# A change to a kernel

A Trainium2 kernel in raw Bass. Each change is traced through the code before it is run; then its result is given, and at the end why.

## The inputs

The reference program's inputs, by name, type and shape:

~~~text
x: float32 [32, 512, 512]
ctx_1024: float32 [32, 512, 512]
itok_SxS2_0_2016: int32 [512, 512]
L0_xattn_igate_w: float32 [8, 1536]
L0_xattn_igate_b: float32 [8]
L0_xattn_fgate_w: float32 [8, 1536]
L0_xattn_fgate_b: float32 [8]
L0_xattn_rpe: float32 [2017, 512]
L0_xattn_ln_w: float32 [512]
L0_xattn_ln_b: float32 [512]
L0_ffn_base_w: float32 [512, 512]
L0_ffn_base_b: float32 [512]
L0_ffn_gate_w: float32 [10, 512]
L0_ffn_lora_A: float32 [8, 16, 512]
L0_ffn_lora_B: float32 [8, 512, 16]
~~~

## The kernel

This version passes the check below. Parts that the changes do not touch are left out, as marked.

~~~python
from contextlib import ExitStack
import concourse.bass as bass
from concourse import mybir
P = 128
F32 = mybir.dt.float32
I32 = mybir.dt.int32
U32 = mybir.dt.uint32
ALU = mybir.AluOpType
ACT = mybir.ActivationFunctionType
AX_X = mybir.AxisListType.X
BANK = 512
LN_EPS = 1e-5
NORM_EPS = 1e-6
ROUTE_SCALING = 2.0
class Stage:
    BEFORE = 3
    def __init__(self, sem, steps):
        self.sem, self.steps = sem, list(steps)
# ... lines 19 to 27 left out
    def done(self, rnd, name, back=0):
        return rnd * self.n + ((self.BEFORE - back) * self.n + self.number[name])
    def at(self, rnd, name, back=0):
        return self.sem, self.done(rnd, name, back)
    def inc(self, name):
        return self.sem, self.step(name)
class Line:
    def __init__(self, sem, steps):
        self.sem, self.steps = sem, list(steps)
        self.number = {s: n + 1 for n, s in enumerate(self.steps)}
        self.taken = 0
    def inc(self, name):
        assert self.steps[self.taken] == name, (name, self.steps[self.taken])
        self.taken += 1
        return self.sem, 1
    def at(self, name):
        return self.sem, self.number[name]
class TwoRounds:
    def __init__(self, early, late):
        self.early, self.late = early, late
    def part(self, name):
# ... lines 49 to 52 left out
    def at(self, rnd, name, back=0):
        return self.part(name).at(rnd, name, back)
    def inc(self, name):
        return self.part(name).inc(name)
# ... lines 57 to 59 left out
def build(nc, x, ctxt, hops, igate_w, igate_b, fgate_w, fgate_b, rpe, ln_w, ln_b,
          base_w, base_b, gate_w, lora_A, lora_B, out):
    B, S, DIM = x.shape
    NH = igate_w.shape[0]
    DH = DIM // NH
    KT = DIM // P
    ST = S // P
    E_ALL = gate_w.shape[0]
    E, RANK = lora_A.shape[0], lora_A.shape[1]
    ER = E * RANK
    HPT = P // DH
    assert HPT == 2 and ER == P and B * HPT * 2 == P and ST == 4 and KT == 4
    VG = P // B
    SEG_GROUPS = P // VG
    GROUPS = S // VG
    QUARTERS = 4
    X_BUFS = 3
    DIAG = P // QUARTERS
    ROW_SETS = 6
    BODIES = SEG_GROUPS // QUARTERS
    FG = 32
    GR = FG + NH
    GW = P // KT
    Q_OFF = {3: 0, 0: 512, 2: 640, 1: 1024}
    CAUSAL = P * ST * (ST + 1) // 2
    BLOCKS = [[(0, 0), (0, 1), (0, 2), (0, 3)], [(1, 1), (1, 2), (1, 3), (3, 3)], [(2, 2), (2, 3)]]
    RUNS = [[(0, 0, 4 * P)], [(1, 0, 3 * P), (3, 3 * P, P)], [(2, 0, 2 * P)]]
    WIDTH = [4 * P, 4 * P, 2 * P]
    UNITS = len(BLOCKS) * (NH // HPT)
    DECAYS = 4
    DOUBLES = UNITS // 2
# ... lines 91 to 96 stand in the diff
        psum = ctx.enter_context(nc.psum_tensor("psum", [P, 8 * BANK], F32))
        ARENA = 51900
        arena = ctx.enter_context(nc.sbuf_tensor("arena", [P, ARENA], F32))
        top = [0]
        def place(n):
            top[0] += n
            assert top[0] <= ARENA, top[0]
            return arena[:, top[0] - n:top[0]]
        def bank(n, width=BANK):
            return psum[:, n * BANK:n * BANK + width]
        ident = place(P)
        base_wT = place(KT * DIM).rearrange("p (k o) -> p k o", k=KT)
        route_wT = place(KT * (ER + E_ALL)).rearrange("p (k o) -> p k o", k=KT)
        lora_bT = place(DIM)
        gate_qT = place(KT * GW).rearrange("p (k g) -> p k g", k=KT)
        gate_cT = place(KT * GW).rearrange("p (k g) -> p k g", k=KT)
        ln_w1 = place(DIM)
        ln_b_all = place(DIM)
        base_b_all = place(DIM)
        one = place(1)
        eps_col = place(1)
        experts = place(E_ALL)
# ... lines 119 to 138 left out
        lora_b_raw = place(KT * ER).rearrange("p (t e r) -> p t e r", t=KT, e=E)
# ... lines 140 to 150 left out
        top_pair = [place(HPT * S) for _ in range(2)]
        hop_in = [place(HPT * CAUSAL).rearrange("p (e c) -> p e c", e=HPT) for _ in range(2)]
        decay = [place(HPT * 4 * P).rearrange("p (e c) -> p e c", e=HPT) for _ in range(DECAYS)]
        attT = place(S)
        att = [place(ST * DIM).rearrange("p (t h c) -> p t h c", t=ST, h=NH) for _ in range(2)]
        att_sq = place(ST * HPT * VC).rearrange("p (t e c) -> p t e c", t=ST, e=HPT)
# ... lines 157 to 173 left out
        route = place(64)
# ... lines 175 to 205 left out
        for two in TWO_TILES:
            for first in range(2):
                for k in range(BODIES):
                    GROUP += [(two[(c + first) % 2], c, partner(k) if c % 2 else k) for c in quarters]
# ... lines 210 to 226 left out
        LIST_ORDER = [s for two in TWO_TILES for s in two]
# ... lines 228 to 263 left out
        def evacuated_by(step, part):
            return step[0] == "prod" or turned_number[step] % 2 == part
        def turn_bank(step):
            return bank(TURN_BANKS[turned_number[step] % len(TURN_BANKS)])
# ... lines 268 to 279 left out
        pairs = range(NH // HPT)
# ... lines 281 to 288 left out
        dve_p = Stage(sem("dve_p"), [(n, t) for t in (0, 1) for n in ("stats", "mean")] + [("norm", 0), ("norm", 1)] +
# ... lines 290 to 292 left out
                      ["two", "half", "zi", "cum", "a", "cmax", "maxlog"])
        pe_p = Stage(sem("pe_p"), [("c", t) for t in (0, 1, 3, 2)] + [("x", t) for t in tiles] + ["gates", "stats"])
        act_p = Stage(sem("act_p"), [(n, t) for t in (0, 1) for n in ("ln", "rstd")] +
                      [("c", 0), ("c", 1), ("ln", 2), ("rstd", 2), ("c", 3), ("c", 2), ("x", 0), ("x", 1),
                       ("ln", 3), ("rstd", 3), ("x", 2), ("x", 3), "gctx", "abs", "relu", "exp", "ln", "floor", "stats"])
        pool_p = Stage(sem("pool_p"), [("center", t) for t in tiles])
        hop_loaded = [sem(f"hop_loaded{i}") for i in range(2)]
        pe_a_steps = []
        for d in range(DOUBLES):
            pe_a_steps += [("score", 2 * d), ("score", 2 * d + 1), ("value", 2 * d), ("value", 2 * d + 1)]
        pe_a = Stage(sem("pe_a"), pe_a_steps)
        dve_a = Stage(sem("dve_a"), [("mul", u) for u in units])
        act_a = Stage(sem("act_a"), [("exp", u) for u in units])
        pool_a = Stage(sem("pool_a"), [("mask", u) for u in units])
        act_o = Stage(sem("act_o"), [(n, p) for p in pairs for n in ("turned", "copy", "square")])
        pe_o = Stage(sem("pe_o"), [("back", p) for p in pairs])
        dve_o = Stage(sem("dve_o"), [(n, p) for p in pairs for n in ("sum", "sq_sum")] +
                      ["pos", "den", "eps", "square", "var", "last", "sum_sq", "var_all"])
        act_n = Stage(sem("act_n"), ["head_ln", "head_rs"])
        xr_loaded = [sem(f"xr_loaded{i}") for i in range(2)]
        out_stored = [sem(f"out_stored{i}") for i in range(2)]
        ROUTER = ["top", "where", "which", "second", "both", "pick", "guard", "rpick", "mix"]
        NORM = ["minus", "ln", "rstd", "shift", "norm"]
        LAYER = ["x1", "stats", "mean"]
# ... lines 317 to 329 stand in the diff
            if 3 <= d:
                act_f_steps[part].append(("exp", d - 3))
            if 2 <= d < DOUBLES:
                act_f_steps[part] += [(n, d - 2) for n in NORM]
            if 3 <= d:
                act_f_steps[part].append(("mixT", d - 3))
            if 2 <= d < DOUBLES:
                act_f_steps[part].append(("xT", d - 2))
            if d == 2:
                pe_f_steps[part].append(("turn", 0))
            if 3 <= d:
                pe_f_steps[part].append(("mix", d - 3))
            if 3 <= d < DOUBLES:
                pe_f_steps[part].append(("turn", d - 2))
            if 3 <= d:
                pe_f_steps[part].append(("base", d - 3))
            if 2 <= d < DOUBLES:
                pe_f_steps[part].append(("route", d - 2))
        dve_f = TwoRounds(*(Stage(sem(f"dve_f{i}"), dve_f_steps[i]) for i in range(2)))
        act_f = TwoRounds(*(Stage(sem(f"act_f{i}"), act_f_steps[i]) for i in range(2)))
        pe_f = TwoRounds(*(Stage(sem(f"pe_f{i}"), pe_f_steps[i]) for i in range(2)))
# ... lines 351 to 362 left out
        hop_load = [[d.rearrange("(e p b) v m -> p b v e m", b=B, e=HPT) for d in ds] for ds in hop_dram]
# ... lines 364 to 371 left out
        jobs.append(([lora_a_raw[:, k * P:(k + 1) * P] for k in range(KT)], P, ER, route_wT[:, :, 0:ER], 1.0, True))
        jobs.append(([gate_raw[0:E_ALL, k * P:(k + 1) * P] for k in range(KT)], E_ALL, E_ALL,
                     route_wT[:, :, ER:ER + E_ALL], 1.0, True))
# ... lines 375 to 406 left out
        def hop_copy(engine, copy, line, o, part):
# ... lines 408 to 410 left out
            if o[0] == "diag":
                at = P * s + DIAG * o[2]
                copy(rowsT[c % 2][:, :, :, at:at + DIAG],
                     turn_bank(o).rearrange("p (k v m) -> p v k m", k=KT, v=VG)).then_inc(*line.inc(o))
            elif o[0] == "pack":
# ... lines 416 to 421 left out
                last.then_inc(*line.inc(o))
            elif o[0] == "turn":
                copy(rowsT[c % 2][:, o[2], :, o[3] * P:(o[3] + 1) * P],
                     turn_bank(o).rearrange("p (k m) -> p k m", k=KT)).then_inc(*line.inc(o))
            else:
# ... lines 427 to 429 left out
                i = 1 - part
                width = hop_width(n)
                lo = (i * VG + v) * width
                copy(hop_out[out_of(n)][:, lo:lo + width], bank(3 + 2 * (v % 2) + i, width)).then_inc(*line.inc(o))
        @block.sync
        def _(sp):
# ... lines 436 to 443 left out
            sp.dma_start(gate_raw[0:E_ALL, :], gate_w[:, :]).then_inc(weights_loaded, 16)
# ... lines 445 to 504 left out
            def load_top(r, p):
# ... lines 506 to 508 left out
                two = slice(HPT * S * p, HPT * S * (p + 1))
                sp.dma_start(top_pair[p % 2], top_rows[r.b, two].partition_broadcast(P)).then_inc(top_loaded[p % 2], 16)
            def load_residual(r, t):
                sp.wait_ge(*dve_f.at(r.b, ("x1", (t - 2) % ST), 1 if t < 2 else 0))
# ... lines 513 to 516 left out
            def store_out(r, t):
                tile = r.b * ST + t
                sp.wait_ge(*dve_f.at(r.b, ("out", t)))
# ... lines 520 to 573 left out
        def _(pool):
# ... lines 575 to 580 left out
            nc.gpsimd.iota(experts.bitcast(I32), pattern=[[1, E_ALL]], base=0,
# ... lines 582 to 621 left out
            def run(rn, rp, ra, rf, rg):
                def mask_future(r, u):
                    pool.wait_ge(act_a.sem, act_a.done(r.b, ("exp", u)))
                    d = decay[u % DECAYS]
                    if u % 3 == 1:
                        for at in (0, 3 * P):
                            last = nc.gpsimd.affine_select(out=d[:, :, at:at + P], in_=d[:, :, at:at + P],
                                                           compare_op=ALU.is_ge, fill=0.0, base=0,
                                                           pattern=[[0, HPT], [1, P]], channel_multiplier=-1)
                    else:
                        last = nc.gpsimd.affine_select(out=d[:, :, 0:P], in_=d[:, :, 0:P], compare_op=ALU.is_ge,
                                                       fill=0.0, base=0, pattern=[[0, HPT], [1, P]],
                                                       channel_multiplier=-1)
                    last.then_inc(pool_a.sem, pool_a.step(("mask", u)))
                def with_bias(r, t):
                    pool.wait_ge(*dve_f.at(r.b, ("x1", t)))
                    pool.wait_ge(*dve_f.at(r.b, ("out", (t - 2) % ST), 1 if t < 2 else 0))
                    nc.gpsimd.tensor_tensor(x1_b[t % 2], x1[t % 2], base_b_all, ALU.add).then_inc(
                        *pool_f.inc(("x1_b", t)))
                def scale(r, t):
                    pool.wait_ge(xr_loaded[t % 2], r.b * 32 + 16 * (t // 2 + 1))
                    nc.gpsimd.tensor_tensor(x_res[t % 2], x_res[t % 2], ln_b_all, ALU.add).then_inc(
                        *pool_f.inc(("x_b", t)))
                    pool.wait_ge(act_n.sem, act_n.done(r.b, "head_rs"))
                    pool.wait_ge(dve_o.sem, dve_o.done(r.b, "last"))
                    pool.wait_ge(*dve_f.at(r.b, ("x1", (t - 1) % ST), 1 if t < 1 else 0))
                    nc.gpsimd.tensor_tensor(att_w, att[r.par][:, t, :, :],
                                            head_rs[:, t, :].unsqueeze(2).to_broadcast([P, NH, DH]),
                                            ALU.mult).then_inc(*pool_f.inc(("scale", t)))
                    pool.wait_ge(*pool_f.at(r.b, ("scale", t)))
                    flat = att_w.rearrange("p h d -> p (h d)")
                    nc.gpsimd.tensor_tensor(flat, flat, ln_w1, ALU.mult).then_inc(*pool_f.inc(("weight", t)))
                def center(t):
                    pool.wait_ge(dve_p.sem, dve_p.done(rp.b, ("vmean", t)))
                    pool.wait_ge(pe_a.sem, pe_a.done(rp.b, ("value", UNITS - 1), 2))
                    nc.gpsimd.tensor_tensor(values[rp.par][:, t, :, 0:VC],
                                            context[:, t, :].rearrange("p (h d) -> p h d", h=NH)[:, :, 0:VC],
                                            value_mean[t % 2].unsqueeze(2).to_broadcast([P, NH, VC]),
                                            ALU.add).then_inc(pool_p.sem, pool_p.step(("center", t)))
# ... lines 661 to 698 left out
        def _(act):
            def rstd(stage, rnd, ln, power, dst, variance, scale=1.0):
                nc.scalar.activation(dst, variance, ACT.Ln, bias=eps_col, scale=scale).then_inc(*stage.inc(ln))
                act.wait_ge(*stage.at(rnd, ln))
                nc.scalar.activation(dst, dst, ACT.Exp, scale=-0.5).then_inc(*stage.inc(power))
            nc.scalar.preload_act_table_set("natural_log_exp_and_others")
            act_q.start(act)
            for st in (act_p, act_a, act_o, act_n, act_f):
                st.start(act)
            for n in range(ST, len(jobs)):
                srcs, rows_in, cols, dst, scale, split = jobs[n]
                act.wait_ge(pe_setup, n + 1)
                src = bank(n % 8, len(srcs) * cols)
# ... lines 712 to 721 left out
            def turned(par, g):
                act.wait_ge(pe_q.sem, pe_q.done(g, "turn"))
                nc.scalar.copy(q_turned[par], bank(QUERY_BANK)).then_inc(act_q.sem, act_q.step("copy"))
# ... lines 725 to 743 left out
            def run(rn, rp, ra, rf, rg):
                def keys(t):
# ... lines 746 to 748 left out
                    nc.scalar.mul(kT[rp.par][:, :, t * P:(t + 1) * P],
                                  bank(C_BANK[t]).rearrange("p (k s) -> p k s", k=KT), K_SCALE).then_inc(
                        act_p.sem, act_p.step(("c", t)))
                def queries(t):
# ... lines 753 to 755 left out
                    nc.scalar.copy(qT[rp.par][:, :, t * P:(t + 1) * P],
                                   bank(X_BANK[t]).rearrange("p (k s) -> p k s", k=KT)).then_inc(
# ... lines 758 to 762 left out
                def unit_decay(r, u):
# ... lines 764 to 769 left out
                    for e in range(HPT):
                        h = HPT * p + e
# ... lines 772 to 776 left out
                def pair_turned(r, p):
                    act.wait_ge(pe_a.sem, pe_a.done(r.b, ("value", 3 * p + 2)))
                    act.wait_ge(pe_o.sem, pe_o.done(r.b, ("back", (p - 1) % 4), 1 if p < 1 else 0))
                    nc.scalar.copy(attT, bank(pair_bank(p))).then_inc(act_o.sem, act_o.step(("turned", p)))
                def pair_out(r, p):
                    got = bank(pair_bank(p)).rearrange("p (t e c) -> p t e c", t=ST, e=HPT)
                    act.wait_ge(pe_o.sem, pe_o.done(r.b, ("back", p)))
# ... lines 784 to 786 left out
                    nc.scalar.copy(att[r.par][:, :, HPT * p:HPT * (p + 1), :], got).then_inc(
                        act_o.sem, act_o.step(("copy", p)))
                    act.wait_ge(dve_o.sem, dve_o.done(r.b, ("sq_sum", (p - 1) % 4), 1 if p < 1 else 0))
                    nc.scalar.square(att_sq, got[:, :, :, 0:VC]).then_inc(act_o.sem, act_o.step(("square", p)))
# ... lines 791 to 797 left out
                def ffn_norm(r, t):
                    act.wait_ge(*dve_f.at(r.b, ("mean", t)))
                    nc.scalar.mul(f_stats[:, 8:9], f_stats[:, 6:7], -1.0).then_inc(*act_f.inc(("minus", t)))
                    rstd(act_f, r.b, ("ln", t), ("rstd", t), f_stats[:, 7:8], f_stats[:, 7:8])
                    act.wait_ge(*act_f.at(r.b, ("rstd", t)))
                    nc.scalar.mul(f_stats[:, 8:9], f_stats[:, 8:9], f_stats[:, 7:8]).then_inc(
                        *act_f.inc(("shift", t)))
                    act.wait_ge(*act_f.at(r.b, ("shift", t)))
                    act.wait_ge(*pe_f.at(r.b, ("turn", (t - 1) % ST), 1 if t < 1 else 0))
                    nc.scalar.activation(ffn_x, x1[t % 2], ACT.Identity, bias=f_stats[:, 8:9],
                                         scale=f_stats[:, 7:8]).then_inc(*act_f.inc(("norm", t)))
                def second_weight(r, t):
                    act.wait_ge(*dve_f.at(r.b, ("top", t)))
                    nc.scalar.activation(route[:, 2:3], route[:, 8:9], ACT.Exp, bias=route[:, 9:10],
                                         scale=-1.0).then_inc(*act_f.inc(("exp", t)))
                def mix_turned(r, t):
                    act.wait_ge(*pe_f.at(r.b, ("mix", t)))
                    act.wait_ge(*pe_f.at(r.b, ("base", (t - 1) % ST), 1 if t < 1 else 0))
                    nc.scalar.copy(mixT, bank(7)[:, MIX_AT:MIX_AT + P]).then_inc(*act_f.inc(("mixT", t)))
                def ffn_turned(r, t):
                    act.wait_ge(*pe_f.at(r.b, ("turn", t)))
                    act.wait_ge(*pe_f.at(r.b, ("base", (t - 2) % ST), 1 if t < 2 else 0))
                    nc.scalar.copy(ffn_xT[t % 2].rearrange("p k s -> p (k s)"), bank(7)).then_inc(
                        *act_f.inc(("xT", t)))
                def gate_context():
                    act.wait_ge(pe_p.sem, pe_p.done(rp.b, "gates"))
                    act.wait_ge(dve_p.sem, dve_p.done(rp.b, "a", 1))
                    nc.scalar.copy(g_ctx[0:2 * GW, :], bank(GATE_BANK)[2 * GW:4 * GW, :]).then_inc(
# ... lines 826 to 844 left out
                def gate_columns():
# ... lines 846 to 848 left out
                    nc.scalar.copy(statT[rp.par],
                                   bank(6).rearrange("p (t s) -> p t s", t=ST)[:, :, 0:GR]).then_inc(
# ... lines 851 to 955 left out
        def _(dve):
            dve_q.start(dve)
            for st in (dve_p, dve_a, dve_o, dve_f):
# ... lines 959 to 966 left out
            for n in range(ST):
                srcs, rows_in, cols, dst, scale, split = jobs[n]
                dve.wait_ge(pe_setup, n + 1)
                nc.vector.tensor_copy(dst, bank(n % 8, len(srcs) * cols)).then_inc(hops_evac, 1)
# ... lines 971 to 982 left out
            nc.vector.tensor_tensor(mgate_sum[0:GW, :], mgate_raw[0:GW, DIM:2 * DIM], mgate_raw[0:GW, 2 * DIM:3 * DIM],
                                    ALU.add).then_inc(dve_setup, 1)
            nc.vector.tensor_scalar(ln_w1, ln_w1, 1.0, None, ALU.add).then_inc(dve_setup, 1)
# ... lines 986 to 1017 left out
            def run(rn, rp, ra, rf, rg):
# ... lines 1019 to 1030 left out
                def value_means(t):
# ... lines 1032 to 1034 left out
                    nc.vector.tensor_reduce(value_mean[t % 2], context[:, t, :].rearrange("p (h d) -> p h d", h=NH),
                                            AX_X, ALU.add).then_inc(dve_p.sem, dve_p.step(("vsum", t)))
# ... lines 1037 to 1039 left out
                def gates_1():
                    dve.wait_ge(act_p.sem, act_p.done(rp.b, "gctx"))
                    got = bank(GATE_BANK)
                    nc.vector.tensor_tensor(got[GW:2 * GW, :], got[GW:2 * GW, :], g_ctx[GW:2 * GW, :],
                                            ALU.add).then_inc(dve_p.sem, dve_p.step("two"))
                    if rp.b:
                        dve.wait_ge(igate_moved, rp.b * 16)
                    nc.vector.scalar_tensor_tensor(g_zi[0:GW, :], got[0:GW, :], g_b[0:GW, :], g_ctx[0:GW, :],
                                                   ALU.add, ALU.add).then_inc(dve_p.sem, dve_p.step("half"))
                    dve.wait_ge(dve_p.sem, dve_p.done(rp.b, "half"))
                    nc.vector.tensor_tensor(g_zi[0:GW, :], g_zi[0:GW, :], got[GW:2 * GW, :],
                                            ALU.add).then_inc(dve_p.sem, dve_p.step("zi"))
                def gates_2():
                    dve.wait_ge(act_p.sem, act_p.done(rp.b, "ln"))
                    dve.wait_ge(act_p.sem, act_p.done(rp.b, "floor", 1))
                    nc.vector.tensor_tensor_scan(g_c[0:NH, :], g_l[0:NH, :], g_m[0:NH, :], 0.0, ALU.add,
                                                 ALU.add).then_inc(dve_p.sem, dve_p.step("cum"))
                def gates_3():
                    dve.wait_ge(dve_p.sem, dve_p.done(rp.b, "cum"))
                    dve.wait_ge(pe_p.sem, pe_p.done(rp.b, "stats", 1))
                    dve.wait_ge(igate_moved, rp.b * 16 + 16)
                    nc.vector.tensor_tensor(g_rows[0:NH, :], g_i, g_c[0:NH, :], ALU.add).then_inc(
                        dve_p.sem, dve_p.step("a"))
                    dve.wait_ge(dve_p.sem, dve_p.done(rp.b, "a"))
                    if rp.b:
                        dve.wait_ge(top_stored, rp.b * 16)
                    nc.vector.tensor_tensor_scan(g_z[0:NH, :], g_rows[0:NH, :], g_rows[0:NH, :], -3.0e38, ALU.max,
                                                 ALU.max).then_inc(dve_p.sem, dve_p.step("cmax"))
                    dve.wait_ge(dve_p.sem, dve_p.done(rp.b, "cmax"))
                    nc.vector.tensor_tensor(g_c[0:NH, :], g_z[0:NH, :], g_c[0:NH, :], ALU.subtract).then_inc(
                        dve_p.sem, dve_p.step("maxlog"))
                def unit_weights(u):
                    dve.wait_ge(pe_a.sem, pe_a.done(ra.b, ("score", u)))
                    dve.wait_ge(pool_a.sem, pool_a.done(ra.b, ("mask", u)))
                    width = WIDTH[u % 3]
                    got = psum[:, (u % 2) * 2 * BANK:(u % 2 + 1) * 2 * BANK].rearrange("p (e c) -> p e c", e=HPT)
                    d = decay[u % DECAYS][:, :, 0:width]
                    nc.vector.tensor_tensor(d, got[:, :, 0:width], d, ALU.mult).then_inc(
                        dve_a.sem, dve_a.step(("mul", u)))
# ... lines 1079 to 1087 stand in the diff
                    total = att[r.par][:, :, :, VC]
                    floor = statT[r.par][:, :, FG:GR]
                    def then(name):
                        dve.wait_ge(dve_o.sem, dve_o.done(r.b, name))
                    nc.vector.scalar_tensor_tensor(head_n, total, -1.0, floor, ALU.mult, ALU.max).then_inc(
                        dve_o.sem, dve_o.step("pos"))
                    then("pos")
                    nc.vector.tensor_tensor(head_n, total, head_n, ALU.max).then_inc(dve_o.sem, dve_o.step("den"))
                    then("den")
                    nc.vector.tensor_scalar(head_n, head_n, NORM_EPS, None, ALU.add).then_inc(
                        dve_o.sem, dve_o.step("eps"))
                    then("eps")
                    nc.vector.scalar_tensor_tensor(head_n, head_n, LN_EPS, head_n, ALU.mult, ALU.mult).then_inc(
                        dve_o.sem, dve_o.step("square"))
                    then("square")
                    dve.wait_ge(*pool_f.at(r.b, ("scale", ST - 1), 1))
                    nc.vector.scalar_tensor_tensor(head_rs, head_sq, 1.0 / DH, head_n, ALU.mult, ALU.add).then_inc(
                        dve_o.sem, dve_o.step("var"))
                    nc.vector.tensor_scalar(total, head_sum, -1.0, None, ALU.mult).then_inc(
                        dve_o.sem, dve_o.step("last"))
                    then("last")
                    nc.vector.scalar_tensor_tensor(head_n, head_sum, 1.0 / DH, head_sum, ALU.mult, ALU.mult).then_inc(
                        dve_o.sem, dve_o.step("sum_sq"))
                    then("sum_sq")
                    nc.vector.tensor_tensor(head_rs, head_rs, head_n, ALU.add).then_inc(
                        dve_o.sem, dve_o.step("var_all"))
                def output(r, t):
                    dve.wait_ge(*pe_f.at(r.b, ("base", t)))
                    dve.wait_ge(*pool_f.at(r.b, ("x1_b", t)))
                    dve.wait_ge(out_stored[t % 2], r.b * 32 + 16 * (t // 2) + 32)
                    nc.vector.tensor_tensor(out_tile[t % 2], bank(6), x1_b[t % 2], ALU.add).then_inc(
                        *dve_f.inc(("out", t)))
                def router(r, t):
# ... lines 1121 to 1127 stand in the diff
                        dve.wait_ge(*dve_f.at(r.b, (name, t)))
                    dve.wait_ge(*pe_f.at(r.b, ("route", t)))
                    nc.vector.max(top8, scores).then_inc(*dve_f.inc(("top", t)))
                    then("top")
                    nc.vector.max_index(where8, top8, scores).then_inc(*dve_f.inc(("where", t)))
                    then("where")
                    nc.vector.tensor_reduce(which, where8[:, 0:2].unsqueeze(2), AX_X, ALU.max).then_inc(
                        *dve_f.inc(("which", t)))
                    then("which")
                    dve.wait_ge(*act_f.at(r.b, ("exp", t)))
                    nc.vector.tensor_scalar(second, experts[:, 0:E], which[:, 1:2], gap, ALU.is_equal,
                                            ALU.mult).then_inc(*dve_f.inc(("second", t)))
                    then("second")
                    nc.vector.scalar_tensor_tensor(weight, experts[:, 0:E], which[:, 0:1], second, ALU.is_equal,
                                                   ALU.add).then_inc(*dve_f.inc(("both", t)))
# ... lines 1143 to 1149 stand in the diff
                    dve.wait_ge(*pe_f.at(r.b, ("mix", (t - 1) % ST), 1 if t < 1 else 0))
                    nc.vector.scalar_tensor_tensor(mix.rearrange("p (e r) -> p e r", e=E),
                                                   Z[:, 0:ER].rearrange("p (e r) -> p e r", e=E), rd,
                                                   weight.unsqueeze(2).to_broadcast([P, E, RANK]), ALU.mult,
                                                   ALU.mult).then_inc(*dve_f.inc(("mix", t)))
                def layer(r, t):
                    i = t % 2
                    dve.wait_ge(pool_f.sem, pool_f.done(r.b, ("weight", t)))
                    dve.wait_ge(*pool_f.at(r.b, ("x1_b", (t - 2) % ST), 1 if t < 2 else 0))
                    nc.vector.tensor_tensor(x1[i], att_w.rearrange("p h d -> p (h d)"), x_res[i],
                                            ALU.add).then_inc(*dve_f.inc(("x1", t)))
                    dve.wait_ge(*dve_f.at(r.b, ("x1", t)))
                    nc.vector.bn_stats(f_stats[:, 0:6], x1[i]).then_inc(*dve_f.inc(("stats", t)))
                    dve.wait_ge(*dve_f.at(r.b, ("stats", t)))
                    dve.wait_ge(*act_f.at(r.b, ("norm", (t - 1) % ST), 1 if t < 1 else 0))
                    nc.vector.bn_aggr(f_stats[:, 6:8], f_stats[:, 0:6]).then_inc(*dve_f.inc(("mean", t)))
                def two_weights(d):
                    unit_weights(2 * d)
                    unit_weights(2 * d + 1)
                def first_stats(r):
                    stats_query(r, 0)
                    stats_query(r, 1)
                def first_norms(r):
                    norm_query(r, 0)
                    norm_query(r, 1)
                if rp and not ra:
                    first_stats(rp)
                    first_norms(rp)
                if rg:
                    router(rg, 3)
                if ra:
# ... lines 1181 to 1186 stand in the diff
                if rp:
                    stats_query(rp, 2)
                if ra:
                    two_weights(1)
                if rf:
                    layer(rf, 0)
                if rp:
                    stats_query(rp, 3)
                    norm_query(rp, 2)
                    value_means(0)
                    norm_query(rp, 3)
                if ra:
# ... lines 1199 to 1207 stand in the diff
                    value_means(3)
                if rf:
                    router(rf, 0)
                if rp:
                    gates_1()
# ... lines 1213 to 1227 stand in the diff
                    gates_3()
                if rf:
                    output(rf, 1)
                    layer(rf, 3)
                if rf:
                    router(rf, 2)
                if ra:
                    two_weights(5)
                if rn:
# ... lines 1237 to 1242 stand in the diff
                    first_norms(rn)
            batch_loop(dve, run)
        @block.tensor
        def _(pe):
            pe_q.start(pe)
            for st in (pe_p, pe_a, pe_o, pe_f):
                st.start(pe)
            pe.wait_ge(pool_setup, 2)
            pe.wait_ge(dve_setup, 3)
            for n, (srcs, rows_in, cols, dst, scale, split) in enumerate(jobs):
                if n == ST:
                    pe.wait_ge(weights_loaded, N_WEIGHTS)
                if n == len(jobs) - 2:
                    pe.wait_ge(dve_setup, 6)
                if 8 <= n < 8 + ST:
                    pe.wait_ge(hops_evac, n - 7)
                if n >= 8 + ST:
                    pe.wait_ge(weights_evac, n - 7 - ST)
                for i, src in enumerate(srcs):
                    last = nc.tensor.transpose(bank(n % 8)[:, i * cols:(i + 1) * cols], src,
# ... lines 1263 to 1266 left out
            def queries(g):
                pe.wait_ge(dve_q.sem, dve_q.done(g, "norm"))
                pe.wait_ge(act_q.sem, act_q.done(g, "copy", 1))
                for k in range(KT):
                    last = nc.tensor.transpose(bank(QUERY_BANK)[:, k * P:(k + 1) * P], x_norm[:, k * P:(k + 1) * P], ident)
                last.then_inc(pe_q.sem, pe_q.step("turn"))
            queries(0)
            def copied(steps):
                for part, line in ((0, dve_h), (1, act_h)):
                    own = [o for o in steps if evacuated_by(o, part)]
                    if own:
                        pe.wait_ge(*max((line.at(o) for o in own), key=lambda at: at[1]))
            for n in range(GROUPS):
# ... lines 1280 to 1282 left out
                for o in hop_order(n):
# ... lines 1284 to 1298 left out
                    else:
# ... lines 1300 to 1302 left out
                        if v == 0:
                            pe.wait_ge(act_q.sem, act_q.done(n, "copy"))
                        of = [("prod", n, v - 2)] if v >= 2 else [("prod", n - 1, v + 2)] if n else []
                        copied(of + diag_steps(n) + pack_steps(n) + turn_steps(n, v))
                        for p in range(KT):
                            for e in range(HPT):
                                at = (3 + 2 * (v % 2) + e) * BANK
                                half = slice(e * DH, (e + 1) * DH)
                                last = nc.tensor.matmul(
                                    psum[p * B:(p + 1) * B, at:at + width],
                                    qt[half, p, v, :], rowsT[c % 2][half, v, p, 0:width], start=True, stop=True)
                    last.then_inc(*pe_h.inc(o))
            hops_over(pe)
            pe.wait_ge(dve_setup, 10)
            def run(rn, rp, ra, rf, rg):
                def turn(b, src):
                    for k in range(KT):
                        last = nc.tensor.transpose(bank(b)[:, k * P:(k + 1) * P], src[:, k * P:(k + 1) * P], ident)
                    return last
                def turn_context(t):
                    if t == 0:
# ... lines 1324 to 1335 stand in the diff
                def turn_queries(t):
                    pe.wait_ge(dve_p.sem, dve_p.done(rp.b, ("norm", t)))
                    if t == 0:
                        pe.wait_ge(act_p.sem, act_p.done(rp.b, "stats", 1))
                        if rg:
                            pe.wait_ge(*dve_f.at(rg.b, ("out", ST - 1)))
                    else:
                        pe.wait_ge(act_p.sem, act_p.done(rp.b, (("c", 3), ("x", 0), ("x", 2))[t - 1]))
                    turn(X_BANK[t], xq_norm[t % 2]).then_inc(pe_p.sem, pe_p.step(("x", t)))
                def gates():
# ... lines 1346 to 1351 stand in the diff
                                                    src[:, k, :], start=(i == 0), stop=(i == 1))
                    last.then_inc(pe_p.sem, pe_p.step("gates"))
                def gate_stats():
                    pe.wait_ge(dve_p.sem, dve_p.done(rp.b, "a"))
                    pe.wait_ge(act_p.sem, act_p.done(rp.b, "floor"))
                    if rf:
                        pe.wait_ge(*dve_f.at(rf.b, ("out", 1)))
                    for k in range(KT):
                        last = nc.tensor.transpose(bank(6)[:, k * P:k * P + GR], g_rows[0:GR, k * P:(k + 1) * P],
                                                   ident[0:GR, 0:GR])
                    last.then_inc(pe_p.sem, pe_p.step("stats"))
                def scores(u):
                    p, k = u // 3, u % 3
                    pe.wait_ge(dve_a.sem, dve_a.done(ra.b, ("mul", (u - 2) % UNITS), 1 if u < 2 else 0))
                    if u == 0:
                        pe.wait_ge(act_p.sem, act_p.done(ra.b, ("x", ST - 1)))
                    at = [((u % 2) * 2 + e) * BANK for e in range(HPT)]
                    for n, (j, col, width) in enumerate(RUNS[k]):
                        for e in range(HPT):
                            half = slice(e * DH, (e + 1) * DH)
                            nc.tensor.matmul(psum[:, at[e] + col:at[e] + col + width],
                                             kT[ra.par][half, p, j * P:(j + 1) * P],
                                             qT[ra.par][half, p, j * P:j * P + width],
                                             start=(n == 0), stop=False, skip_group_check=True)
                def hop_scores(u):
                    p, k = u // 3, u % 3
                    at = [((u % 2) * 2 + e) * BANK for e in range(HPT)]
                    if k == 0:
                        pe.wait_ge(hop_loaded[p % 2], (ra.b * 2 + p // 2 + 1) * (16 * ST * QUARTERS))
                    for n, (j, i) in enumerate(BLOCKS[k]):
                        for e in range(HPT):
                            last = nc.tensor.matmul(psum[:, at[e] + n * P:at[e] + (n + 1) * P],
                                                    hop_in[p % 2][:, e, Q_OFF[i] + j * P:Q_OFF[i] + (j + 1) * P],
                                                    ident, is_transpose=True, start=False, stop=True,
                                                    skip_group_check=True)
                    last.then_inc(pe_a.sem, pe_a.step(("score", u)))
                def weigh(u):
                    p, k = u // 3, u % 3
                    if u == 0:
                        pe.wait_ge(pool_p.sem, pool_p.done(ra.b, ("center", ST - 1)))
                        if rp:
                            pe.wait_ge(act_p.sem, act_p.done(rp.b, ("c", 0)))
                    if u == 3 and rp:
# ... lines 1395 to 1400 stand in the diff
                    pe.wait_ge(dve_a.sem, dve_a.done(ra.b, ("mul", u)))
                    for n, (j, at, width) in enumerate(RUNS[k]):
                        for e in range(HPT):
                            last = nc.tensor.matmul(psum[e * DH:(e + 1) * DH,
                                                         pair_bank(p) * BANK + j * P:pair_bank(p) * BANK + j * P + width],
                                                    values[ra.par][:, j, HPT * p + e, :],
                                                    decay[u % DECAYS][:, e, at:at + width],
                                                    start=(k == 0 and n == 0), stop=True, skip_group_check=True)
                    last.then_inc(pe_a.sem, pe_a.step(("value", u)))
                def turn_back(r, p):
                    pe.wait_ge(act_o.sem, act_o.done(r.b, ("turned", p)))
                    turn(pair_bank(p), attT).then_inc(pe_o.sem, pe_o.step(("back", p)))
                def turn_mix(r, t):
                    pe.wait_ge(*dve_f.at(r.b, ("mix", t)))
                    nc.tensor.transpose(bank(7)[:, MIX_AT:MIX_AT + P], mix, ident).then_inc(*pe_f.inc(("mix", t)))
                def turn_ffn(r, t):
                    pe.wait_ge(*act_f.at(r.b, ("norm", t)))
                    if t:
                        pe.wait_ge(*act_f.at(r.b, ("mixT", t - 1)))
                    else:
                        if rg:
# ... lines 1422 to 1424 left out
                    turn(7, ffn_x).then_inc(*pe_f.inc(("turn", t)))
                def routes(r, t):
                    pe.wait_ge(*act_f.at(r.b, ("xT", t)))
                    for k in range(KT):
                        last = nc.tensor.matmul(bank(7)[:, 0:ER + E_ALL], ffn_xT[t % 2][:, k, :],
                                                route_wT[:, k, :], start=(k == 0), stop=(k == KT - 1))
                    last.then_inc(*pe_f.inc(("route", t)))
                def base(r, t):
                    if t:
                        pe.wait_ge(*dve_f.at(r.b, ("out", t - 1)))
# ... lines 1435 to 1438 left out
                    elif rg:
                        pe.wait_ge(*dve_f.at(rg.b, ("out", ST - 1)))
                    for k in range(KT):
# ... lines 1442 to 1445 left out
                        nc.tensor.matmul(bank(6), ffn_xT[t % 2][:, k, :], base_wT[:, k, :], start=(k == 0), stop=False)
# ... lines 1447 to 1449 left out
                    nc.tensor.matmul(bank(6), mixT, lora_bT, start=False, stop=True).then_inc(*pe_f.inc(("base", t)))
# ... lines 1451 to 1511 left out
~~~

## The check

Each version is built for the chip and then run in the instruction-level simulator with its race detector on. The run must end, and the outputs must be finite and agree with the reference within bounds. A version can fail by a data race, a semaphore race, a deadlock, NaN or inf, wrong values, a read of memory that it has not written, or a refusal by the build. The simulator fills memory that was never written with NaN and refuses most reads of bytes that still belong to an earlier tile.

## Change 1, to the kernel above

~~~diff
--- before.py
+++ after.py
@@ -91,6 +91,8 @@
     VC = DH - 1
     def Z_SECOND(z):
         return z[:, ER + E_ALL:ER + E_ALL + E]
+    def Z_GUARD(z):
+        return z[:, ER + E_ALL + E:ER + E_ALL + E + 1]
     with ExitStack() as ctx:
         def sem(name):
             return ctx.enter_context(nc.semaphore(name))
@@ -317,13 +319,13 @@
         dve_f_steps, act_f_steps, pe_f_steps = [[[], []] for _ in range(3)]
         for d in range(1, DOUBLES + 1):
             part = d // DOUBLES
-            if 3 <= d:
+            if 3 <= d and d != 4:
                 dve_f_steps[part] += [(n, d - 3) for n in ROUTER]
             if d < 3:
                 dve_f_steps[part] += [(n, d - 1) for n in LAYER]
             if d == 3:
-                dve_f_steps[part] += [(n, 2) for n in LAYER]
-            if 3 <= d:
+                dve_f_steps[part] += [("out", 0)] + [(n, 2) for n in LAYER] + [(n, 1) for n in ROUTER]
+            if 4 <= d:
                 dve_f_steps[part].append(("out", d - 3))
             if d == 4:
                 dve_f_steps[part] += [(n, 3) for n in LAYER]
@@ -1079,9 +1081,12 @@
                 def pair_sums(r, p):
                     two = slice(HPT * p, HPT * (p + 1))
                     got = bank(pair_bank(p)).rearrange("p (t e c) -> p t e c", t=ST, e=HPT)
-                    dve.wait_ge(act_o.sem, act_o.done(r.b, ("square", p)))
+                    dve.wait_ge(pe_o.sem, pe_o.done(r.b, ("back", p)))
                     nc.vector.tensor_reduce(head_sum[:, :, two], got[:, :, :, 0:VC], AX_X, ALU.add).then_inc(
                         dve_o.sem, dve_o.step(("sum", p)))
+                def pair_squares(r, p):
+                    two = slice(HPT * p, HPT * (p + 1))
+                    dve.wait_ge(act_o.sem, act_o.done(r.b, ("square", p)))
                     nc.vector.tensor_reduce(head_sq[:, :, two], att_sq, AX_X, ALU.add).then_inc(
                         dve_o.sem, dve_o.step(("sq_sum", p)))
                 def head_variance(r):
@@ -1121,7 +1126,8 @@
                     Z = bank(7)[:, 0:ER + E_ALL]
                     scores = Z[:, ER:ER + E_ALL]
                     second = Z_SECOND(bank(7))
-                    gap, den, dz, rd = (route[:, c:c + 1] for c in range(2, 6))
+                    gap, den, rd = (route[:, c:c + 1] for c in range(2, 5))
+                    dz = Z_GUARD(bank(7))
                     top8, where8, which = route[:, 8:16], route[:, 16:24].bitcast(U32), route[:, 24:26]
                     weight = route[:, 52:52 + E]
                     def then(name):
@@ -1143,7 +1149,7 @@
                     then("both")
                     nc.vector.tensor_reduce(den, weight, AX_X, ALU.add).then_inc(*dve_f.inc(("pick", t)))
                     then("pick")
-                    nc.vector.scalar_tensor_tensor(dz, den, 0.0, den, ALU.is_le, ALU.add).then_inc(*dve_f.inc(("guard", t)))
+                    nc.vector.tensor_scalar(dz, den, 0.0, den, ALU.is_le, ALU.add).then_inc(*dve_f.inc(("guard", t)))
                     then("guard")
                     nc.vector.reciprocal(rd, dz).then_inc(*dve_f.inc(("rpick", t)))
                     then("rpick")
@@ -1181,6 +1187,7 @@
                     two_weights(0)
                 if rf:
                     pair_sums(rf, 3)
+                    pair_squares(rf, 3)
                     head_variance(rf)
                 if rg:
                     output(rg, 3)
@@ -1199,9 +1206,12 @@
                     two_weights(2)
                 if rp:
                     value_means(1)
+                if ra:
+                    pair_sums(ra, 0)
+                if rp:
                     value_means(2)
                 if ra:
-                    pair_sums(ra, 0)
+                    pair_squares(ra, 0)
                 if rf:
                     layer(rf, 1)
                 if rp:
@@ -1213,15 +1223,14 @@
                 if ra:
                     two_weights(3)
                 if rf:
+                    output(rf, 0)
                     layer(rf, 2)
+                    router(rf, 1)
                 if rp:
                     gates_2()
                 if ra:
                     pair_sums(ra, 1)
-                if rf:
-                    output(rf, 0)
-                if rf:
-                    router(rf, 1)
+                    pair_squares(ra, 1)
                 if ra:
                     two_weights(4)
                 if rp:
@@ -1237,6 +1246,7 @@
                     first_stats(rn)
                 if ra:
                     pair_sums(ra, 2)
+                    pair_squares(ra, 2)
                 if rf:
                     output(rf, 2)
                 if rn:
@@ -1324,12 +1334,14 @@
                         pe.wait_ge(ctx_loaded, rp.b * 16 + 16)
                         if rf:
                             pe.wait_ge(dve_o.sem, dve_o.done(rf.b, ("sum", 2)))
+                            pe.wait_ge(act_o.sem, act_o.done(rf.b, ("square", 2)))
                     elif t == 1:
                         if rg:
                             pe.wait_ge(*act_f.at(rg.b, ("mixT", ST - 1)))
                     elif t == 2:
                         if rf:
                             pe.wait_ge(dve_o.sem, dve_o.done(rf.b, ("sum", 3)))
+                            pe.wait_ge(act_o.sem, act_o.done(rf.b, ("square", 3)))
                     else:
                         pe.wait_ge(act_p.sem, act_p.done(rp.b, ("c", 1)))
                     turn(C_BANK[t], context[:, t, :]).then_inc(pe_p.sem, pe_p.step(("c", t)))
@@ -1346,6 +1358,7 @@
                     pe.wait_ge(act_p.sem, act_p.done(rp.b, ("x", ST - 1)))
                     if ra:
                         pe.wait_ge(dve_o.sem, dve_o.done(ra.b, ("sum", 0)))
+                        pe.wait_ge(act_o.sem, act_o.done(ra.b, ("square", 0)))
                     for i, (w, src) in enumerate(((gate_qT, qT[rp.par]), (gate_cT, kT[rp.par]))):
                         for k in range(KT):
                             last = nc.tensor.matmul(bank(GATE_BANK)[k * GW:(k + 1) * GW, :], w[:, k, :],
@@ -1395,6 +1408,7 @@
                         pe.wait_ge(act_p.sem, act_p.done(rp.b, ("c", 2)))
                     if k == 0:
                         pe.wait_ge(dve_o.sem, dve_o.done(ra.b, ("sum", (p - 2) % 4), 1 if p < 2 else 0))
+                        pe.wait_ge(act_o.sem, act_o.done(ra.b, ("square", (p - 2) % 4), 1 if p < 2 else 0))
                         if p == 2 and rp:
                             pe.wait_ge(act_p.sem, act_p.done(rp.b, "gctx"))
                             pe.wait_ge(dve_p.sem, dve_p.done(rp.b, "zi"))
~~~

### Trace

1. The hunks, in order.
- H1: new `Z_GUARD(z)`, one column at `ER + E_ALL + E` of its argument.
- H2: `dve_f_steps` is reordered. At d = 3 it gains `("out", 0)`, LAYER 2 and ROUTER 1. At d = 4 ROUTER is skipped, and "out" is appended only for d ≥ 4.
- H3: `pair_sums` now waits on `pe_o` `("back", p)` instead of `act_o` `("square", p)`, then reads `bank(pair_bank(p))`. The reduce of `att_sq` moves to a new `pair_squares`, which takes the "square" wait.
- H4: `dz` moves from `route` (SBUF) to PSUM bank 7; `gap, den, rd` become `route` columns 2, 3, 4.
- H5: the guard becomes `tensor_scalar(dz, den, 0.0, den, is_le, add)`.
- H6 to H9: `pair_squares` is called after each `pair_sums`; `pair_sums(ra, 0)` moves ahead of `value_means(2)`; `output(rf, 0)` moves ahead of `layer(rf, 2)`, and `router(rf, 1)` directly after it.
- H10 to H12: TensorE's `turn_context`, `gates` and `weigh` each gain a wait on `act_o` `("square", ·)`.

2. H2 against the call order. NH // HPT = 4, so UNITS = 3·4 = 12 and DOUBLES = 6. The new list is:
- d = 1: LAYER 0. d = 2: LAYER 1.
- d = 3: ROUTER 0, out 0, LAYER 2, ROUTER 1.
- d = 4: out 1, LAYER 3.
- d = 5: ROUTER 2, out 2.
- d = 6 (part 1): ROUTER 3, out 3.

The calls for `rf` run `layer 0`, `layer 1`, `router 0`, `output 0`, `layer 2`, `router 1`, `output 1`, `layer 3`, `router 2`, `output 2`. Then `router(rg, 3)` and `output(rg, 3)` open the next trip. List and calls agree step for step, and each name appears once.

3. `dve_o` order. Its list is `("sum", p), ("sq_sum", p)` for p = 0..3, then the variance steps. The calls give sum 0, sq_sum 0 (`value_means(2)` between them increments `dve_p`), sum 1, sq_sum 1, sum 2, sq_sum 2, and in the next trip sum 3, sq_sum 3, `head_variance`. The counts are unchanged.

4. H3, who touches the pair bank after `turn_back`. TensorE writes it and signals: `turn(pair_bank(p), attT).then_inc(pe_o.sem, pe_o.step(("back", p)))`. Two readers follow.
- ScalarE, `pair_out`: `act.wait_ge(pe_o.sem, pe_o.done(r.b, ("back", p)))`, then `nc.scalar.copy(att[...], got)` and `nc.scalar.square(att_sq, got[:, :, :, 0:VC])`, with `got = bank(pair_bank(p))`.
- VectorE, new `pair_sums`: `dve.wait_ge(pe_o.sem, pe_o.done(r.b, ("back", p)))`, then `tensor_reduce(head_sum[:, :, two], got[:, :, :, 0:VC], ...)` on the same bank, all 128 partitions.

Before the change the VectorE read waited on `("square", p)`, which fires after ScalarE's last read of the bank. That wait now sits in `pair_squares`, after the PSUM read.

5. Does anything else order the two readers? Take batch 0, p = 0. With BEFORE = 3 and four steps, "back" 0 is value 3·4 + 1 = 13 on `pe_o`, if numbering follows `Line` (the lines of `Stage` that number steps are left out). Both engines wait for the same value.
- VectorE ahead of `pair_sums(ra, 0)`: `two_weights(2)` waits on `pe_a` score 4, 5 and `pool_a` mask 4, 5, which follow `act_a` exp 4, 5. `value_means(1)` has its waits left out. No printed wait names `act_o` `("copy", 0)` or `("square", 0)`.
- ScalarE between its "back" wait and the copy: lines 784 to 786 are left out. Before `square` it waits on `("sq_sum", (p - 1) % 4)`, an earlier pair, which says nothing of `("sum", p)`. A ScalarE wait on `("sum", p)` in the left-out lines would have deadlocked the passing version, where sum p waited on square p.
- p = 3: `pair_sums(rf, 3)` follows `two_weights(0)`, again with only `pe_a` and `pool_a` waits. ScalarE's call order is left out, so a chain through exp 0, 1 cannot be shown for this trip.
- p = 1 follows `gates_2`, which waits on `act_p` "ln"; p = 2 follows `first_stats(rn)`. Neither names `act_o`.

The Trainium skill, page "PSUM — Partial Sum Buffer", states that two different engines on one bank and quadrant at once raise a collision error, a ScalarE read against a VectorE read included. Both reads span all four quadrants of one bank and are released by the same increment. On the printed lines this is an unordered bank conflict.

6. H10 to H12. Since "sum p" no longer implies "square p", TensorE needs its own wait before overwriting the bank. `turn_context` for t = 0 and t = 2, `gates` and `weigh` each add it beside the "sum" wait, with the same pair index and the same `back` argument. These order TensorE's next write after both readers; they do not order the readers against each other. Square p waits on sq_sum p − 1, which the old chain through sum p already required, so TensorE gains no new cycle.

7. `pair_squares`. It waits on `("square", p)` before reading `att_sq`, and ScalarE's next square waits on `("sq_sum", p)`. Both directions on `att_sq` are covered.

8. H4 and H5. `dz` is one fp32 column just past `second`, which already lives in bank 7; a 4-byte VectorE write to PSUM is legal. It is written at "guard", and `then("guard")` precedes `reciprocal(rd, dz)`. `rd` is written at "rpick" and read after `then("rpick")`. `den` at column 3 follows `then("pick")`; `gap` stays at column 2, where `second_weight` writes. The guard computes (den ≤ 0) + den, with `den` as tensor and as pointer scalar, the same value as before. Two of the other engines' uses of bank 7: `turn_mix` waits on `("mix", t)`, later than "rpick", and `routes` follows `("xT", t)`, so ScalarE's "xT" read of the bank ended before the router began. The value of `MIX_AT` is left out; the mix transpose lands after `dz` is consumed either way.

9. Moved `output(rf, 0)`, deadlock question. It waits on `("base", 0)`, which needs mixT 0, mix 0 and so router 0, already issued. In `pe_f_steps` at d = 3 the order is mix 0, turn 1, base 0; turn 1 needs norm 1, from `layer(rf, 1)`, already issued. In `act_f_steps` at d = 3 the order is exp 0, NORM 1, mixT 0, xT 1, none needing layer 2. `router(rf, 1)` needs route 1 and exp 1; exp 1 waits on top 1 and precedes NORM 2. The interleaving with other stages on TensorE, ScalarE and GpSimd is left out, so a cycle there is possible but not shown: `router(rf, 1)` now precedes `gates_2` and `pair_sums(ra, 1)`.

10. Weighing. Step lists, `att_sq`, `dz` and TensorE's bank reuse hold. The fault the printed lines show is in steps 4 and 5: the VectorE reduce of `got` and ScalarE's copy and square of `got` share a PSUM bank with no wait between them, first at `pair_sums(ra, 0)` of the first batch. A deadlock from the reordering is only possible and would come later in that trip. The forecast is a data race, as a PSUM bank conflict.

Verdict before the run: it fails with a data race (chance of passing: 14 in 100).

### Result

The version failed with a data race.

~~~text
PsumBankConflict: PSUM bank conflict (core 0): DVE READ(psum) and the earlier Activation READ(psum) both use PSUM bank 4, partitions 0-31, and nothing orders them: the earlier instruction is Activation instruction #1607 and engine DVE is only synchronized with Activation instructions through #1603.
Prior Instruction I-14499 : ACT Activation wait:S[dve_o]>=40 out=[dt.float32@arena_set+38373:[[51900, 128], [1, 504]]] in=[dt.float32@psum_set+2048:[[4096, 128], [64, 8], [1, 63]], 0, 1, 0] func=ActivationFunctionType.Square  update:S[act_o]++1
Current Instruction I-24367 : DVE TensorReduce wait:S[pe_o]>=13 out=[dt.float32@arena_set+38877:[[51900, 128], [8, 4], [1, 2]]] in=[dt.float32@psum_set+2048:[[4096, 128], [64, 8], [1, 63]]] op=AluOpType.add axis=AxisListType.X  update:S[dve_o]++1
~~~

## Trying a fix

Steps 4 and 5 found it: ScalarE's square, #1607 on bank 4, and VectorE's sum, released by `pe_o` 13, have no order; VectorE knows ScalarE only through #1603. The sum must follow "copy", and the square must leave the bank, keeping the early sum.

~~~diff
--- before.py
+++ after.py
@@ -790,5 +790,7 @@
                         act_o.sem, act_o.step(("copy", p)))
                     act.wait_ge(dve_o.sem, dve_o.done(r.b, ("sq_sum", (p - 1) % 4), 1 if p < 1 else 0))
-                    nc.scalar.square(att_sq, got[:, :, :, 0:VC]).then_inc(act_o.sem, act_o.step(("square", p)))
+                    act.wait_ge(act_o.sem, act_o.done(r.b, ("copy", p)))
+                    nc.scalar.square(att_sq, att[r.par][:, :, HPT * p:HPT * (p + 1), 0:VC]).then_inc(
+                        act_o.sem, act_o.step(("square", p)))
                 def head_roots(r):
                     act.wait_ge(dve_o.sem, dve_o.done(r.b, "var_all"))
@@ -1082,5 +1084,5 @@
                     two = slice(HPT * p, HPT * (p + 1))
                     got = bank(pair_bank(p)).rearrange("p (t e c) -> p t e c", t=ST, e=HPT)
-                    dve.wait_ge(pe_o.sem, pe_o.done(r.b, ("back", p)))
+                    dve.wait_ge(act_o.sem, act_o.done(r.b, ("copy", p)))
                     nc.vector.tensor_reduce(head_sum[:, :, two], got[:, :, :, 0:VC], AX_X, ALU.add).then_inc(
                         dve_o.sem, dve_o.step(("sum", p)))
~~~

"copy" becomes ScalarE's last read of the pair bank, and the sum waits for it. The square reads the same fp32 values from `att` after its own wait on "copy", so no count or space changes. "copy" precedes "square", so the sum waits on less than in the passing version. The remaining risk is a deadlock from the moved `router(rf, 1)` against left-out ScalarE order; passing is more likely than not. Chance of passing: 72 in 100.

The patched version passed the check.

The pass confirms the cure: for each pair, VectorE's sum follows ScalarE's only printed read of what `turn_back` wrote to the bank. A chip was not used. The patch gives up the overlap of sum and copy, while the sum may still overlap the square. The try's "must" is too strong: the sum waiting for a square left in the bank would also order the readers (it gives up the early sum). The TensorE waits on "square" are now more than the bank needs, since "sum" follows "copy".

## Why change 1 failed

The rule comes from the Trainium skill, page "PSUM — Partial Sum Buffer": two engines may not use one bank and quadrant at once, even if both only read. Before the change, `pair_sums` waited for `("square", p)`, which followed ScalarE's reads of the bank. A run on a chip can go wrong when the reads overlap in time (not run): that page reports a `PSUM_COLLISION` error and mostly wrong data for colliding readers.

The trace in hindsight. Steps 4 and 5 decided it: they found two readers of the pair bank released by one increment. One detail of step 10 is off: the reordered calls stand under `if rf:`, and by step 3 a batch is `rf` one trip after it is `ra`, so a deadlock from them would come in a later trip, not later in the trip of the first batch's `pair_sums(ra, 0)`.

Step 5 leaned on left-out lines: the numbering in `Stage`, the waits of `value_means` and of `pair_out`, and ScalarE's call order. The message shows the count 13, and that no left-out wait orders the square and the sum of pair 0. Pairs 1 to 3 were not reported.

Step 9 left a deadlock open on unprinted interleaving. The patched version keeps the earlier `output(rf, 0)` and `router(rf, 1)`, the PSUM `dz` and the `tensor_scalar` guard, and its run ended, so no deadlock came with that order. The pass covers these hunks together; none was run alone.

To carry over. When a PSUM reader's wait is moved from another engine's step to the producer's step, list every engine that uses that bank and check that uses of one quadrant by different engines are still ordered against each other. A ScalarE read and a VectorE read of one bank and quadrant conflict when nothing orders them, even though neither writes.
